# A change to a kernel

A Trainium2 kernel in raw Bass. Each change is traced through the code before it is run; then its result is given, and at the end why.

## The inputs

From the reference program:

~~~python
kernel_name = 'mk_perceiver_d2_seqx_r4_f7acd6'
~~~

The reference program's inputs, by name, type and shape:

~~~text
x: float32 [2, 256, 256]
ctx_1024: float32 [2, 4096, 256]
L0_xattn_Wq: float32 [256, 256]
L0_xattn_bq: float32 [256]
L0_xattn_Wk: float32 [256, 256]
L0_xattn_bk: float32 [256]
L0_attn_Wq: float32 [256, 256]
L0_attn_bq: float32 [256]
L0_attn_Wk: float32 [256, 256]
L0_attn_bk: float32 [256]
L0_attn_Wv: float32 [256, 256]
L0_attn_bv: float32 [256]
L0_attn_Wo: float32 [256, 256]
L0_attn_bo: float32 [256]
L0_attn_beta: float32 [1]
L0_ffn_cn_w1: float32 [256, 256]
L0_ffn_cn_b1: float32 [256]
L0_ffn_cn_w2: float32 [256, 128]
L0_ffn_cn_b2: float32 [128]
L0_ffn_cn_w3: float32 [128, 64]
L0_ffn_cn_b3: float32 [64]
L0_ffn_cn_w4: float32 [64, 1]
L0_ffn_cn_b4: float32 [1]
L0_ffn_gc_w1: float32 [256, 128]
L0_ffn_gc_b1: float32 [128]
L0_ffn_gc_w2: float32 [128, 64]
L0_ffn_gc_b2: float32 [64]
L0_ffn_gc_w3: float32 [64, 1]
L0_ffn_gc_b3: float32 [1]
L0_ffn_adaptive_range: float32 [1]
L1_xattn_Wq: float32 [256, 256]
L1_xattn_bq: float32 [256]
L1_xattn_Wk: float32 [256, 256]
L1_xattn_bk: float32 [256]
L1_xattn_Wv: float32 [256, 256]
L1_xattn_bv: float32 [256]
L1_attn_Q: float32 [16, 64, 256]
L1_attn_K: float32 [16, 64, 256]
L1_attn_VO: float32 [16, 256, 256]
L1_ffn_in_proj_w: float32 [768, 256]
L1_ffn_in_proj_b: float32 [768]
L1_ffn_out_proj_w: float32 [256, 256]
L1_ffn_out_proj_b: float32 [256]
L1_ffn_ln1_g: float32 [256]
L1_ffn_ln1_b: float32 [256]
L1_ffn_ln2_g: float32 [256]
L1_ffn_ln2_b: float32 [256]
L1_ffn_wg: float32 [256, 8]
L1_ffn_w1: float32 [8, 256, 1024]
L1_ffn_b1: float32 [8, 1024]
L1_ffn_w2: float32 [8, 1024, 256]
L1_ffn_b2: float32 [8, 256]
~~~

## The kernel

This version passes the check below. Parts that the changes do not touch are left out, as marked.

~~~python
from contextlib import ExitStack
from itertools import chain
import math
import numpy as np
import concourse.bass as bass
from concourse import mybir
ALU = mybir.AluOpType
ACT = mybir.ActivationFunctionType
AX = mybir.AxisListType
F32 = mybir.dt.float32
F16 = mybir.dt.float16
U32 = mybir.dt.uint32
P = 128
B, SEQ, D = 2, 256, 256
N = B * SEQ
NT = N // P
DC = D // P
KV = 4096
CH = 512
NCH = KV // CH
KT = CH // P
NG = B * NCH
NU = NT
NJ = NU * NCH
SRING = 11
AHEAD = 3
TURN = 2
PRING = 3
EPS = 1e-5
SHIFT = 10 * math.log(2.0)
VO_SCALE = 64.0
SCALES = (1.0 / 32, 1.0 / 16)
# ... lines 33 to 36 left out
FC = FF // P
CYCLES = 3
COLS = ["x_bq0", "x_bq1", "x_bk0", "x_bk1", "y_bq0", "y_bq1", "y_bk0", "y_bk1", "cn_b1_0", "cn_b1_1", "cn_b2",
        "cn_b3", "cn_b4", "gc_b1", "gc_b2", "gc_b3", "beta", "ar", "sgn0", "sgn1", "neghalf"]
COL = {n: i for i, n in enumerate(COLS)}
NORMS = [("x", 0), ("x", 1), ("a", 0), ("f", 0), ("y", 0), ("a", 1), ("f", 1), ("y", 1), ("l", 0), ("l", 1), ("m", 0),
         ("m", 1)]
NORM = {n: i for i, n in enumerate(NORMS)}
POOL_CUTS = NCH
LA_WAIT = 4
def steps_of(order):
    return [(kind, u, c) for kind, u, c0, c1 in order for c in range(c0, c1)]
ORDER = steps_of([step for u in range(0, NU, 2) for step in (
    ("S", u, 0, 8), ("S", u + 1, 0, 3), ("A", u, 0, 4), ("S", u + 1, 3, 8), ("A", u, 4, 8), ("A", u + 1, 0, 8))])
PREP_AT = [0, 1, 2, 3, 4, 5, 6, 8, 11, 14, 16, 23, 25, 27, 29]
SIDE_AT = (
# ... lines 53 to 57 left out
def acc_bank(u):
    return 6 if u % 2 == 0 else 1
def side_banks(what, b=0):
    return (4, 5, 7) if what == "x" else (2, 3, 7) if (what, b) != ("l", 1) else (4, 5, 7)
def side_steps(L, half, steps):
    for _ in range(SIDE_AT[L].count(half)):
        next(steps, None)
def ahead(order, i, n):
    j = i + n
    return order[j][1:] if 0 <= j < len(order) and order[j][0] == "A" else None
def finishes(order, i, n):
    j = i - n
    return order[j][1] if 0 <= j < len(order) and order[j][0] == "A" and order[j][2] == NCH - 1 else None
def build(nc, x, ctx, consts, cols, w_x, w_a, w_ao, b_a, w_f1, w_f2, w_f3, w_f4, w_g1, w_g2, w_g3, w_y, w_yv, b_yv,
          w_l, w_vo, w_in, w_out, rows6, w_gate, w_e1, b_e1, w_e2, b_e2, consts6, out):
    with ExitStack() as stack:
        def sb(name, shape, dt=F32):
            return stack.enter_context(nc.sbuf_tensor(name, shape, dt))
        sems = {}
        def s(name):
            if name not in sems:
                sems[name] = stack.enter_context(nc.semaphore(name))
            return sems[name]
        ps = stack.enter_context(nc.psum_tensor("ps", [P, 8, 512], F32))
        def bank(i, **dims):
            return ps[:, i, :] if not dims else ps[:, i, :].rearrange("p (a b) -> p a b", **dims)
        ctx_nat = sb("ctx_nat", [P, B * KV // P * D])
        ctx_tr = sb("ctx_tr", [P, DC * B * KV])
        arena = sb("arena", [P, 8192])
        work = sb("work", [P, 4096])
        wts = sb("wts", [P, 4224])
        X = sb("X", [P, NT, D])
        pth = sb("pth", [P, 2, CH], F16)
        ptl = sb("ptl", [P, 2, CH], F16)
        qtl = sb("qtl", [P, 2, DC, N], F16)
        const = sb("const", [P, 3, P])
        ident, tri, tris = const[:, 0, :], const[:, 1, :], const[:, 2, :]
# ... lines 95 to 106 left out
        CN = ctx_nat[:, :].bitcast(F16).rearrange("p (t h d) -> p t h d", h=2, d=D)
        CT = ctx_tr[:, :].bitcast(F16).rearrange("p (c h k) -> p c h k", c=DC, h=2)
        S = arena[:, 0:SRING * CH].rearrange("p (n k) -> p n k", n=SRING)
        pt3 = arena[:, SRING * CH:(SRING + 1) * CH].bitcast(F16).rearrange("p (h k) -> p h k", h=2)
        PH, PL = [pth[:, 0], pth[:, 1], pt3[:, 0]], [ptl[:, 0], ptl[:, 1], pt3[:, 1]]
        stage = work[:, 0:2048].rearrange("p (r t d) -> p r t d", r=2, d=D)
        xn = work[:, 2048:2560].rearrange("p (t d) -> p t d", d=D)
        xnT = work[:, 2560:3072].rearrange("p (c n) -> p c n", c=DC)
        qT = work[:, 3072:3584].rearrange("p (c n) -> p c n", c=DC)
        ident16 = work[:, 3584:3648].bitcast(F16)
        on = work[:, 3584:3840]
        onT = work[:, 3840:4096].rearrange("p (c n) -> p c n", c=DC)
        wa = arena[:, 6144:7680].rearrange("p (c n) -> p c n", c=DC)
        wao = arena[:, 7680:8192].rearrange("p (c n) -> p c n", c=DC)
        F2 = work[:, 0:2048].rearrange("p (t f) -> p t f", t=2)
        qk2 = [work[:, 3072:3584], work[:, 2048:2560]]
        v2 = work[:, 3584:4096].rearrange("p (t d) -> p t d", t=2)
        t2 = work[:, 2560:3072]
        s2 = sb("s2", [P, P])
        h1, h2, h3 = work[:, 0:512].rearrange("p (c n) -> p c n", c=2), work[:, 512:768], work[0:64, 768:1024]
        th, cpl, tw = work[:, 1024:1280], work[:, 1280:1536], work[:, 1536:2048].rearrange("p (c n) -> p c n", c=2)
        def cut(a, shape, **dims):
            n = int(np.prod(shape))
            ap = wts[0:P, a:a + n]
            return ap if len(shape) == 1 else ap.rearrange("p (c n) -> p c n", c=shape[0])
        wx = wts[:, 0:1024].rearrange("p (w c n) -> p w c n", w=2, c=DC)
        ba = wts[:, 1024:2048]
        wyv = cut(2048, (DC, D))
        byv = wts[:, 2560:2816]
        wf1 = cut(2816, (DC, D))
        wf2 = cut(3328, (DC, P))
        wf3 = wts[:, 3584:3648]
        wf4 = wts[0:64, 3648:3776]
        wg1 = cut(3776, (DC, P))
        wg2 = wts[:, 4032:4096]
        wg3 = wts[0:64, 4096:4224]
        wl_stage = ctx_nat[:, 0:4096].rearrange("p (j n) -> p j n", j=H5 // 2)
        wl = ctx_nat[:, 4096:8192].bitcast(F16).rearrange("p (j h n) -> p j h n", j=H5 // 2, h=2)
        QK5 = ctx_tr[:, 0:8192].bitcast(F16).rearrange("p (h j i n) -> p h j i n", h=2, j=H5 // 2, i=2)
        xl5 = [a.bitcast(F16).rearrange("p (h t d) -> p h t d", h=2, t=2) for a in (wts[:, 0:512], ctx_tr[:, 12800:13312])]
        xT5 = work[:, 2560:3584].bitcast(F16).rearrange("p (h c n) -> p h c n", h=2, c=DC)
        P5 = ctx_tr[:, 14336:15360].rearrange("p (r t u) -> p r t u", r=2, t=2)
        oT5 = ctx_tr[:, 15360:16384].bitcast(F16).rearrange("p (r h c n) -> p r h c n", r=2, h=2, c=DC)
        vo = arena[:, :].bitcast(F16).rearrange("p (n h c d) -> p n h c d", n=H5, h=2, c=DC)
        vo_stage = work[:, 0:2048].rearrange("p (h c n) -> p h c n", h=4, c=DC)
        nb5, l5 = small[:, 40:44].rearrange("p (r t) -> p r t", r=2), small[:, 44:48].rearrange("p (r t) -> p r t", r=2)
        tail, rest = ctx_tr[:, 12288:16384], arena[:, 4096:8192]
        w1 = ctx_nat[:, :].rearrange("p (e c f) -> p e c f", e=E6, c=DC)
        w2 = [ctx_tr[:, 2048 * e:2048 * e + 2048] if e < 6 else arena[:, 2048 * (e - 6):2048 * (e - 5)] for e in range(E6)]
        w2 = [w.rearrange("p (f n) -> p f n", f=FC) for w in w2]
        w6i = work[:, 0:1536].rearrange("p (c n) -> p c n", c=DC)
        w6o = work[:, 1536:2048].rearrange("p (c n) -> p c n", c=DC)
        r6 = wts[:, 0:2048]
        b6i, b6o, ln1g, ln1b, ln2g, ln2b = (r6[:, a:z] for a, z in ((0, 768), (768, 1024), (1024, 1280), (1280, 1536),
                                                                    (1536, 1792), (1792, 2048)))
        b2r = wts[:, 2816:3840].rearrange("p (g n) -> p g n", g=E6 // 2)
        wgt = wts[:, 3840:3856].rearrange("p (c n) -> p c n", c=DC)
        b1c = wts[:, 3856:3920].rearrange("p (e f) -> p e f", e=E6)
        x0 = tail[:, 0:1024].rearrange("p (t d) -> p t d", t=NT)
        x0T = tail[:, 1024:2048].rearrange("p (c n) -> p c n", c=DC)
        o6 = tail[:, 2048:3072].rearrange("p (t d) -> p t d", t=NT)
        oT6 = tail[:, 3072:4096].rearrange("p (c n) -> p c n", c=DC)
        qkv = ctx_nat[:, 12288:15360].rearrange("p (t n) -> p t n", t=NT)
        prods = [rest[:, 3072:4096], rest[:, 2048:3072]]
        Sm = rest[:, 0:1024].bitcast(F16).rearrange("p (t n) -> p t n", t=NT)
        ST = rest[:, 1024:2048].bitcast(F16).rearrange("p (g n) -> p g n", g=E6 // 2)
        y1 = tail[:, 3072:4096].bitcast(F16).rearrange("p (h t d) -> p h t d", h=2, t=NT)
        disT = tail[:, 2048:3072].rearrange("p (c n) -> p c n", c=DC)
        yy = tail[:, 3072:4096].bitcast(F16).rearrange("p (g h n) -> p g h n", g=E6 // 2, h=2)
        hh = [tail[:, 1024:2048], work[:, 3072:4096]]
        hT = [rest[:, 2048 + 1024 * i:3072 + 1024 * i].rearrange("p (f n) -> p f n", f=FC) for i in range(2)]
        ys = rest[:, 0:256]
        iota, rev, e64 = work[:, 3072:3584], work[:, 3584:3592], work[:, 3592:3600]
        by_batch = lambda a, j: a.rearrange("p c (b t n) -> p c b t n", b=B, t=2)[:, :, :, j, :]
        id16 = s2[:, 0:64].bitcast(F16)
        m_ = work[:, 2560:3072]
        bst4 = m_[:, 0:24].rearrange("p (t k) -> p t k", t=NT)
        mv4 = m_[:, 24:32].rearrange("p (t k) -> p t k", t=NT)
        rstd4, m8, gate, slot, mw, head, over = (m_[:, 32 + 4 * i:36 + 4 * i] for i in range(7))
        sc = m_[:, 64:96].rearrange("p (j l m h) -> p j l m h", j=2, l=2, m=2)
        smx = m_[:, 96:112].rearrange("p (j l h) -> p j l h", j=2, l=2)
        lg, e8, t8, u8 = (m_[:, 128 + 32 * i:160 + 32 * i].rearrange("p (t e) -> p t e", t=NT) for i in range(4))
        oh = m_[:, 256:272].bitcast(F16).rearrange("p (t e) -> p t e", t=NT)
        ones16, tris16 = (m_[:, 288 + 64 * i:352 + 64 * i].bitcast(F16) for i in range(2))
        x_tiles = x.rearrange("(t p) d -> p t d", p=P)
        ctx_tiles = ctx.rearrange("(g t p) d -> g p t d", p=P, t=KT)
        out_tiles = out.rearrange("(t p) d -> p t d", p=P)
        def queries_times_keys(engine, j):
            q = qkv[:, j:NT:2, 0:256].unsqueeze(2).broadcast_to([P, 2, 2, D])
            k = qkv[:, j:NT:2, 256:512].unsqueeze(1).broadcast_to([P, 2, 2, D])
            return engine.tensor_tensor(prods[j].rearrange("p (l m d) -> p l m d", l=2, m=2), q, k, ALU.mult)
        block = stack.enter_context(nc.Block())
        @block.sync
        def _(sp):
# ... lines 201 to 227 left out
            load_w1 = lambda e: sp.dma_start(w1[:, e], w_e1[e].rearrange("(c p) f -> p c f", p=P)).then_inc(s("w1_in%d" % e), 16)
            load_w2 = lambda e: sp.dma_start(w2[e], w_e2[e].rearrange("(f p) d -> p f d", p=P)).then_inc(s("w2_in%d" % e), 16)
            def load_vo(q):
                if q >= 2:
                    sp.wait_ge(s("vo_hi"), 2 * q - 2)
                    sp.wait_ge(s("vo_lo"), 2 * q - 2)
                sp.dma_start(vo_stage[:, 2 * (q % 2):2 * (q % 2) + 2], w_vo[2 * q:2 * q + 2].rearrange("h (c p) n -> p h c n", p=P))\
                    .then_inc(s("vo_in%d" % (q % 2)), 16)
# ... lines 236 to 249 left out
            sp.wait_ge(s("l_proj"), H5)
            sp.dma_start(work[:, 3072:3600], consts6).then_inc(s("w6_in"), 16)
            for e in range(4):
                load_w1(e)
# ... lines 254 to 269 left out
        def _(pe):
            def turn_norm(what, b):
                k = NORM[what, b]
                pe.wait_ge(s("xn"), k + 1)
                if k == 0:
                    pe.wait_ge(s("const_in"), 32)
                for c in range(DC):
                    for t in range(2):
                        mm = pe.transpose(ps[:, side_banks(what, b)[0], (c * 2 + t) * P:(c * 2 + t + 1) * P],
                                          xn[:, t, c * P:(c + 1) * P], ident)
                mm.then_inc(s("xn_turned"), 1)
# ... lines 281 to 352 left out
            def feed_forward(b):
# ... lines 354 to 359 left out
                for i in range(CYCLES):
# ... lines 361 to 378 left out
                    if i == 0:
                        pe.wait_ge(s("f_gs"), 3 * b + 1)
                        pe.matmul(ps[0:64, 7, 1:2], wg2, g1s, start=True, stop=True).then_inc(s("f_g"), 1)
                    yield
                    pe.wait_ge(s("f_h2"), n + 1)
                    pe.matmul(ps[0:64, 3, SEQ:2 * SEQ], wf3, h2, start=True, stop=True).then_inc(s("f_3"), 1)
                    if i == 0:
                        pe.wait_ge(s("f_gs"), 3 * b + 2)
                        pe.wait_ge(s("wrep"), 2)
                        pe.matmul(ps[:, 7, 2:3], wg3, g2s[0:64, :], start=True, stop=True).then_inc(s("f_g"), 1)
                    yield
                    pe.wait_ge(s("f_h3"), n + 1)
                    if i == 0:
                        pe.wait_ge(s("f_gs"), 3 * b + 3)
                    pe.matmul(ps[:, 7, SEQ:2 * SEQ], wf4, h3, start=True, stop=True).then_inc(s("f_4"), 1)
                    yield
                    yield
# ... lines 396 to 401 left out
            def side(b):
                yield from linear_attention(b)
                yield from feed_forward(b)
                yield from project("y", b)
# ... lines 406 to 438 left out
            def turn(L, u, c):
                j = L * NJ + u * NCH + c
                pe.wait_ge(s("exp"), j + 1)
                if j >= 2:
                    pe.wait_ge(s("pt_hi"), j - 1)
                    pe.wait_ge(s("pt_lo"), j - 1)
                else:
                    pe.wait_ge(s("qt_lo"), B)
                for i in range(KT):
                    mm = pe.transpose(ps[:, 4 + j % 2, i * P:(i + 1) * P], S[:, (j) % SRING, i * P:(i + 1) * P], ident)
                mm.then_inc(s("pt"), 1)
# ... lines 450 to 466 left out
            def finish_turn(u):
                pe.wait_ge(s("y_on"), u + 1)
                if u:
                    pe.wait_ge(s("acc_free"), NU + u)
                for c in range(DC):
                    mm = pe.transpose(ps[:, 6, c * P:(c + 1) * P], on[:, c * P:(c + 1) * P], ident)
                mm.then_inc(s("y_onT_ps"), 1)
            def finish_v(u):
                pe.wait_ge(s("y_onT"), u + 1)
                pe.wait_ge(s("wyv_in"), 32)
                for c in range(DC):
                    mm = pe.matmul(ps[:, 6, D:2 * D], onT[:, c, :], wyv[:, c, :], start=(c == 0), stop=(c == DC - 1))
                mm.then_inc(s("y_v"), 1)
# ... lines 480 to 500 left out
            def enter_low_rank():
                yield
                yield
                turn_norm("l", 0)
                for _ in range(1 + H5 // 2):
                    yield
            def low_rank_attention():
# ... lines 508 to 536 left out
                def turn5(i):
                    pe.wait_ge(s("l_norm"), i + 1)
                    if i >= 2:
                        pe.wait_ge(s("l_pt_lo"), i - 1)
                    for u in range(2):
                        for t in range(2):
                            mm = pe.transpose(ps[:, 2 + i % 2, (2 * u + t) * P:(2 * u + t + 1) * P],
                                              P5[:, i % 2, t, u * P:(u + 1) * P], ident)
                    mm.then_inc(s("l_pt"), 1)
# ... lines 546 to 559 left out
                def out5(i):
                    h, b = i % H5, i // H5
                    pe.wait_ge(s("l_ot_lo"), i + 1)
                    pe.wait_ge(s("vo_lo"), h + 1)
                    for t in range(2):
                        for c in range(DC):
                            for n, (oh, vh) in enumerate(((0, 0), (0, 1), (1, 0))):
                                mm = pe.matmul(ps[:, 6 + b, t * D:(t + 1) * D], oT5[:, i % 2, oh, c, t * P:(t + 1) * P],
                                               vo[:, h, vh, c, :], start=(h == 0 and t == 0 and c == 0 and n == 0),
                                               stop=(h == H5 - 1 and c == DC - 1 and n == 2), skip_group_check=True)
                    mm.then_inc(s("l_vo"), 1)
                early = enter_last()
                pe.wait_ge(s("l_lo"), H5)
                pe.wait_ge(s("l_x_lo"), B)
                for i in range(2 * H5 + 4):
# ... lines 575 to 582 left out
                    if i >= H5 + 4:
                        next(early, None)
            def turn_pair(src, j, n0, name):
                for c in range(DC):
                    for b in range(B):
                        mm = pe.transpose(ps[:, n0 + j, (c * 2 + b) * P:(c * 2 + b + 1) * P],
                                          src[:, 2 * b + j, c * P:(c + 1) * P], ident)
                mm.then_inc(s(name), 1)
            def turn_latents(b, to):
                pe.wait_ge(s("xn"), NORM["m", b] + 1)
                for c in range(DC):
                    for t in range(2):
                        mm = pe.transpose(ps[:, to, (c * 2 + t) * P:(c * 2 + t + 1) * P], x0[:, 2 * b + t, c * P:(c + 1) * P], ident)
                mm.then_inc(s("xn_turned"), 1)
# ... lines 597 to 633 left out
            def experts():
# ... lines 635 to 638 left out
                    pe.wait_ge(s("m_yT"), j + 1)
                    for t in (j, 2 + j):
                        for c in range(DC):
                            mm = pe.matmul(ps[:, 6, t * E6:(t + 1) * E6], x0T[:, c, t * P:(t + 1) * P], wgt[:, c, :],
                                           start=(c == 0), stop=(c == DC - 1))
                mm.then_inc(s("m_logit"), 1)
                pe.wait_ge(s("m_oh"), 1)
                pe.wait_ge(s("id16"), 1)
                pe.matmul(ps[:, 7, 0:NT * E6], tris16, oh.rearrange("p t e -> p (t e)"), start=True, stop=False, skip_group_check=True)
                for k in range(1, NT):
                    mm = pe.matmul(ps[:, 7, k * E6:NT * E6], ones16, oh[:, 0:NT - k, :].rearrange("p t e -> p (t e)"),
                                   start=False, stop=(k == NT - 1), skip_group_check=True)
                mm.then_inc(s("m_cum"), 1)
                pe.wait_ge(s("m_y1_lo"), 2)
                pe.wait_ge(s("id16"), 1)
                for t in range(NT):
                    pe.wait_ge(s("m_S"), t + 1)
                    for c in range(DC):
                        for h in range(2):
                            mm = pe.matmul(ps[:, c, :], y1[:, h, t, c * P:(c + 1) * P], Sm[:, t, :], start=(t == 0 and h == 0),
                                           stop=(t == NT - 1 and h == 1))
                        if t == NT - 1:
                            mm.then_inc(s("m_dis_ps"), 1)
                for g in range(E6 // 2):
                    to = ps[:, 2 + g, 0:SEQ].bitcast(F16)
                    for t in range(NT):
                        mm = pe.transpose(to[:, t * P:(t + 1) * P], Sm[:, t, g * P:(g + 1) * P], id16)
                    mm.then_inc(s("m_ST_ps"), 1)
                def hidden(g):
                    if g == 0:
                        pe.wait_ge(s("m_dis"), 2)
                    else:
                        pe.wait_ge(s("m_h"), 2 * g)
                    for e in (2 * g, 2 * g + 1):
                        pe.wait_ge(s("w1_in%d" % e), 16)
                        o = 64 * (e % 2)
                        for f in range(2):
                            for c in range(DC):
                                mm = pe.matmul(ps[o:o + 64, f, :], disT[:, c, e * CAP:(e + 1) * CAP],
                                               w1[:, e, c, f * 512:(f + 1) * 512], start=(c == 0), stop=(c == DC - 1))
                    mm.then_inc(s("m_h_ps"), 1)
                def turn_hidden(g):
                    pe.wait_ge(s("m_h"), 2 * g + 2)
                    if g == 0:
                        pe.wait_ge(s("m_ST"), 4)
                    else:
                        pe.wait_ge(s("m_hT"), 2 * g)
                    for f in range(FC):
                        mm = pe.transpose(ps[:, 2 + f // 4, (f % 4) * P:(f % 4 + 1) * P], hh[g % 2][:, f * P:(f + 1) * P], ident)
                    mm.then_inc(s("m_hT_ps"), 1)
                def down(g):
                    if g:
                        pe.wait_ge(s("m_y"), g)
                    for half, e in ((0, 2 * g), (0, 2 * g + 1), (1, 2 * g), (1, 2 * g + 1)):
                        pe.wait_ge(s("m_hT"), 2 * g + 1 + half)
                        pe.wait_ge(s("w2_in%d" % e), 16)
                        o = 64 * (e % 2)
                        for f in range(half * FC // 2, (half + 1) * FC // 2):
                            mm = pe.matmul(ps[o:o + 64, 4, 0:D], hT[g % 2][:, f, o:o + 64], w2[e][:, f, :],
                                           start=(f == 0), stop=(f == FC - 1), skip_group_check=True)
                    mm.then_inc(s("m_y_ps"), 1)
                def combine(g):
                    pe.wait_ge(s("m_y"), g + 1)
                    for b in range(B):
                        for t in (2 * b, 2 * b + 1):
                            for h in range(2):
                                mm = pe.matmul(ps[:, 6 + b, (t % 2) * D:(t % 2 + 1) * D], ST[:, g, t * P:(t + 1) * P], yy[:, g, h],
                                               start=(g == 0 and t % 2 == 0 and h == 0), stop=(g == E6 // 2 - 1 and h == 1),
                                               skip_group_check=True)
                        if g == E6 // 2 - 1:
                            mm.then_inc(s("m_comb"), 1)
                G = E6 // 2
                hidden(0)
                for g in range(G):
                    turn_hidden(g)
                    if g + 1 < G:
                        hidden(g + 1)
                    down(g)
                    if g:
                        combine(g - 1)
                combine(G - 1)
            first = project("x", 0)
            for _ in range(4):
                next(first)
            prep(0)
            for _ in first:
                pass
            attend(0, chain(project("x", 1), side(0)))
            attend(1, chain(side(1), enter_low_rank()))
            low_rank_attention()
            last_attention()
            experts()
        @block.scalar
        def _(act):
            def project(what, b):
                k = (what == "y") * B + b
                yield
                yield
                yield
                yield
                act.wait_ge(s("px_qt"), k + 1)
                if k >= 2:
                    act.wait_ge(s("score"), (b + 1) * 2 * NCH)
                act.activation(qtl[:, 0, :, b * SEQ:(b + 1) * SEQ], bank(7, a=DC), ACT.Copy).then_inc(s("qt_hi"), 1)
                yield
            def linear_attention(b):
# ... lines 745 to 801 left out
            def side(b):
                yield from linear_attention(b)
                yield from feed_forward(b)
                yield from project("y", b)
            def cut_hi(g):
                act.wait_ge(s("ctx_in%d" % (g % 2)), 16 * (g // 2 + 1))
                act.activation(CN[:, g * KT:(g + 1) * KT, 0, :], stage[:, g % 2], ACT.Copy).then_inc(s("ctx_hi"), 1)
            def prep_out(g):
                act.wait_ge(s("ctT_ps"), g + 1)
                act.activation(CT[:, :, 0, g * CH:(g + 1) * CH],
                               ps[:, 2, :].bitcast(F16).rearrange("p (c k) -> p c k", c=DC), ACT.Copy).then_inc(s("ctT_hi"), 1)
            def exp(L, u, c):
                j = L * NJ + u * NCH + c
                if c == 0:
                    act.wait_ge(s("ebias"), L * NU + u + 1)
                    act.wait_ge(s("score_copied"), L * NJ + (u + 1) * NCH)
                act.activation(S[:, j % SRING, :], S[:, j % SRING, :], ACT.Exp, bias=ebias[:, u:u + 1],
                               scale=SCALES[L], accum_out=ls[:, u, c:c + 1]).then_inc(s("exp"), 1)
            def pt_hi(L, u, c):
                j = L * NJ + u * NCH + c
                act.wait_ge(s("pt"), j + 1)
                if j >= PRING:
                    act.wait_ge(s("av"), j - PRING + 1)
                act.activation(PH[j % PRING], ps[:, 4 + j % 2, :], ACT.Copy).then_inc(s("pt_hi"), 1)
            def score_copy(L, u, c):
                n = L * NJ + u * NCH + c
                act.wait_ge(s("score"), n + 1)
                if n >= SRING:
                    act.wait_ge(s("pt"), n - SRING + 1)
                act.activation(S[:, n % SRING, :], ps[:, n % 2, :], ACT.Copy).then_inc(s("score_copied"), 1)
# ... lines 832 to 849 left out
            def x_hi(b):
                act.wait_ge(s("xn"), NORM["l", b] + 1)
                act.activation(xl5[b][:, 0], xn, ACT.Copy).then_inc(s("l_x_hi"), 1)
            def xT_hi(b):
                act.wait_ge(s("xn_turned"), NORM["l", b] + 1)
                act.activation(xT5[:, 0, :, b * SEQ:(b + 1) * SEQ], bank(side_banks("l", b)[0], a=DC), ACT.Copy).then_inc(s("l_xT_hi"), 1)
            def enter_low_rank():
                yield
                yield
                x_hi(0)
                xT_hi(0)
                yield
                for j in range(H5 // 2):
                    act.wait_ge(s("wl_in%d" % (j // 2)), 16)
                    act.activation(wl[:, j, 0], wl_stage[:, j], ACT.Copy).then_inc(s("wl_hi"), 1)
                    yield
            def low_rank_attention():
                def vo_hi(h):
                    act.wait_ge(s("vo_in%d" % (h // 2 % 2)), 16 * (h // 4 + 1))
                    act.activation(vo_stage[:, h % 4], vo_stage[:, h % 4], ACT.Copy, scale=VO_SCALE).then_inc(s("vo_scaled"), 1)
                    act.wait_ge(s("vo_scaled"), h + 1)
                    act.activation(vo[:, h, 0], vo_stage[:, h % 4], ACT.Copy).then_inc(s("vo_hi"), 1)
                act.wait_ge(s("av"), 2 * NJ)
                for b in range(B):
                    cols = slice(b * SEQ, (b + 1) * SEQ)
                    for j in range(H5 // 2):
                        n = b * (H5 // 2) + j
                        act.wait_ge(s("l_proj"), n + 1)
                        act.activation(QK5[:, 0, j, :, cols], bank(n % 4, a=2), ACT.Copy).then_inc(s("l_hi"), 1)
                        if n == 2:
                            x_hi(1)
                            xT_hi(1)
                        if n in (7, 9, 11):
                            vo_hi((n - 7) // 2)
                def exp5(i):
                    act.wait_ge(s("l_max"), i + 1)
                    if i >= 2:
                        act.wait_ge(s("l_pt"), i - 1)
                    for t in range(2):
                        act.activation(P5[:, i % 2, t, :], ps[:, i % 2, t * SEQ:(t + 1) * SEQ], ACT.Exp, bias=nb5[:, i % 2, t:t + 1],
                                       scale=1.0 / 16, accum_out=l5[:, i % 2, t:t + 1]).then_inc(s("l_exp"), 1)
                def hi5(i):
                    act.wait_ge(s("l_pt"), i + 1)
                    if i >= 2:
                        act.wait_ge(s("l_pv"), i - 1)
                    act.activation(pth[:, i % 2, :], ps[:, 2 + i % 2, :], ACT.Copy).then_inc(s("l_pt_hi"), 1)
                def oT(i):
                    act.wait_ge(s("l_pv"), i + 1)
                    if i >= 2:
                        act.wait_ge(s("l_vo"), i - 1)
                    act.activation(oT5[:, i % 2, 0], bank(4 + i % 2, a=DC), ACT.Copy).then_inc(s("l_ot_hi"), 1)
                for i in range(2 * H5 + 4):
                    if i < 2 * H5:
                        exp5(i)
                    if 0 <= i - 2 < 2 * H5:
                        hi5(i - 2)
                    if 0 <= i - 3 < 2 * H5:
                        oT(i - 3)
                    if i + 3 < H5:
                        vo_hi(i + 3)
            def last_part():
                def y_hi(g):
                    act.wait_ge(s("m_ys"), g + 1)
                    act.activation(yy[:, g, 0], ys, ACT.Copy).then_inc(s("m_y_hi"), 1)
                for j in range(2):
                    act.wait_ge(s("m_sub"), j + 1)
                    act.activation(sc[:, j], sc[:, j], ACT.Exp, scale=HD6 ** -0.5).then_inc(s("m_exp"), 1)
                    act.wait_ge(s("m_oT_ps"), j + 1)
                    act.activation(by_batch(oT6, j), ps[:, 6 + j, :].rearrange("p (c b n) -> p c b n", c=DC, b=B), ACT.Copy)\
                        .then_inc(s("m_oT"), 1)
                for j in range(2):
                    act.wait_ge(s("m_yT_ps"), j + 1)
                    act.activation(by_batch(x0T, j), ps[:, 4 + j, :].rearrange("p (c b n) -> p c b n", c=DC, b=B), ACT.Copy)\
# ... lines 923 to 929 left out
                for g in (0, 2):
                    act.wait_ge(s("m_ST_ps"), g + 1)
                    act.activation(ST[:, g, :], ps[:, 2 + g, 0:SEQ].bitcast(F16), ACT.Copy).then_inc(s("m_ST"), 1)
                for g in range(E6 // 2):
                    act.wait_ge(s("m_h_ps"), g + 1)
# ... lines 935 to 940 left out
            C = lambda name, n=P: col[0:n, COL[name]:COL[name] + 1]
# ... lines 942 to 955 left out
        def _(pool):
            def layernorm(what, b):
                pool.wait_ge(s("var"), NORM[what, b] + 1)
                nh = col[:, COL["neghalf"]:COL["neghalf"] + 1].broadcast_to([P, 2])
                pool.tensor_tensor(rstd[:, :], mv[:, :, 1], nh, ALU.pow).then_inc(s("rstd"), 1)
            def linear_attention(b):
                layernorm("a", b)
                for t in range(2):
                    n = 2 * b + t
                    pool.wait_ge(s("a_soft"), n + 1)
                    f4 = F2[:, t, :].rearrange("p (h a d) -> p h a d", a=D2, d=D2)
                    k4 = qk2[t][:, D:2 * D].rearrange("p (h a) -> p h a", a=D2).unsqueeze(3).broadcast_to([P, H2, D2, D2])
                    v4 = v2[:, t, :].rearrange("p (h d) -> p h d", d=D2).unsqueeze(2).broadcast_to([P, H2, D2, D2])
                    pool.tensor_tensor(f4, k4, v4, ALU.mult).then_inc(s("a_F"), 1)
# ... lines 970 to 996 left out
            queries_times_keys(pool, 1).then_inc(s("m_prod"), 1)
            for k, pair in enumerate((slice(0, NT, 2), slice(1, NT, 2), slice(0, 2), slice(2, 4))):
                pool.wait_ge(s("m_var"), k + 1)
                pool.tensor_tensor(rstd4[:, pair], mv4[:, pair, 1], nh, ALU.pow).then_inc(s("m_rstd"), 1)
        @block.vector
        def _(dve):
            steps = [0]
            def link(ins):
                steps[0] += 1
                ins.then_inc(s("dve_chain"), 1)
                dve.wait_ge(s("dve_chain"), steps[0])
            told = {}
            def publish(ins, name):
                told[name] = told.get(name, 0) + 1
                ins.then_inc(s(name), 1)
                dve.wait_ge(s(name), told[name])
            C = lambda name, n=P: col[0:n, COL[name]:COL[name] + 1]
            def layernorm(what, b, to=None):
                k = NORM[what, b]
                to = xn if to is None else to
                if what == "x":
                    dve.wait_ge(s("x_in%d" % b), 16)
# ... lines 1019 to 1023 left out
                link(last)
                dve.tensor_scalar(mv[:, :, 1], mv[:, :, 1], EPS, None, ALU.add).then_inc(s("var"), 1)
                yield
                dve.wait_ge(s("rstd"), k + 1)
# ... lines 1028 to 1033 left out
            def turned(what, b):
                k = NORM[what, b]
                dve.wait_ge(s("xn_turned"), k + 1)
                dve.tensor_copy(xnT, bank(side_banks(what)[0], a=DC)).then_inc(s("xnT"), 1)
            def project(what, b):
                k = (what == "y") * B + b
# ... lines 1040 to 1047 left out
                for e in range(DC):
                    last = dve.tensor_scalar(qT[:, e, :], ps[:, b1, e * SEQ:(e + 1) * SEQ], C("%s_bq%d" % (what, e)), None, ALU.add)
                last.then_inc(s("qT"), 1)
                yield
# ... lines 1052 to 1057 left out
                dve.wait_ge(s("qt_hi"), k + 1)
                dve.tensor_tensor(qtl[:, 1, :, b * SEQ:(b + 1) * SEQ], bank(b2, a=DC), qtl[:, 0, :, b * SEQ:(b + 1) * SEQ],
                                  ALU.subtract).then_inc(s("qt_lo"), 1)
                yield
            def linear_attention(b):
# ... lines 1063 to 1079 left out
                for t in range(2):
                    dve.wait_ge(s("a_exp"), 2 * b + t + 1)
                    link(dve.tensor_reduce(s2[:, :], heads4(t), AX.X, ALU.add))
                    link(dve.reciprocal(s2[:, :], s2[:, :]))
                    publish(dve.tensor_tensor(heads4(t), heads4(t), s2[:, :].unsqueeze(2).broadcast_to([P, P, D2]), ALU.mult), "a_soft")
# ... lines 1085 to 1087 left out
                for t in range(2):
# ... lines 1089 to 1091 left out
                    t4 = t2.rearrange("p (h a d) -> p h a d", a=D2, d=D2)
                    for half in range(2):
                        hs = slice(half * 32, half * 32 + 32)
                        cum = ps[:, 2 + half, :].rearrange("p (h a d) -> p h a d", a=D2, d=D2)
                        link(dve.tensor_tensor(t4, cum, q4[:, hs, :].unsqueeze(3).broadcast_to([P, 32, D2, D2]), ALU.mult))
                        link(dve.tensor_reduce(v2[:, t, half * P:(half + 1) * P].rearrange("p (h d) -> p h d", d=D2),
                                               t2.rearrange("p (h a d) -> p h d a", a=D2, d=D2), AX.X, ALU.add))
                        yield
                    link(dve.tensor_tensor(t2[:, 0:D], ps[:, 7, 0:D], qk2[t][:, 0:D], ALU.mult))
                    link(dve.tensor_reduce(s2[:, 0:H2], t2[:, 0:D].rearrange("p (h a) -> p h a", a=D2), AX.X, ALU.add))
                    link(dve.reciprocal(s2[:, 0:H2], s2[:, 0:H2]))
                    v3 = v2[:, t, :].rearrange("p (h d) -> p h d", d=D2)
# ... lines 1104 to 1108 left out
                xs = X[:, 2 * b:2 * b + 2, :]
                link(dve.tensor_tensor(xs, xs, bank(3, a=2), ALU.add))
                link(dve.tensor_tensor(xs, xs, ba[:, 768:1024].unsqueeze(1).broadcast_to([P, 2, D]), ALU.add))
                yield
            def feed_forward(b):
# ... lines 1114 to 1120 left out
                dve.wait_ge(s("xnT"), NORM["f", b] + 1)
                dve.tensor_reduce(gsum, xnT, AX.X, ALU.add).then_inc(s("f_sum"), 1)
                yield
                for i in range(CYCLES):
# ... lines 1125 to 1138 left out
                xs = X[:, 2 * b:2 * b + 2, :]
                link(dve.tensor_tensor(xs, xs, bank(2, a=2), ALU.add))
                yield
            def side(b):
                yield from linear_attention(b)
                yield from feed_forward(b)
                yield from project("y", b)
            def cut_lo(g):
                if g >= POOL_CUTS:
                    return
                dve.wait_ge(s("ctx_in%d" % (g % 2)), 16 * (g // 2 + 1))
                dve.wait_ge(s("ctx_hi"), g + 1)
                dve.tensor_tensor(CN[:, g * KT:(g + 1) * KT, 1, :], stage[:, g % 2], CN[:, g * KT:(g + 1) * KT, 0, :],
                                  ALU.subtract).then_inc(s("ctx_lo"), 1)
            def prep_out(g):
                dve.wait_ge(s("ctT_ps"), g + 1)
                dve.tensor_copy(CT[:, :, 1, g * CH:(g + 1) * CH].bitcast(U32),
                                ps[:, 3, :].bitcast(U32).rearrange("p (c k) -> p c k", c=DC)).then_inc(s("ctT_lo"), 1)
            def score_max(L, u, c):
                n = L * NJ + u * NCH + c
                dve.wait_ge(s("score_copied"), n + 1)
                dve.tensor_reduce(mx[:, u, c:c + 1], S[:, n % SRING, :], AX.X, ALU.max).then_inc(s("score_max"), 1)
                if c < NCH - 1:
                    return
                dve.wait_ge(s("score_max"), n + 1)
                link(dve.tensor_reduce(mrow[:, u:u + 1], mx[:, u, :], AX.X, ALU.max))
                link(dve.tensor_scalar(negb[:, u:u + 1], mrow[:, u:u + 1], rq[:, u:u + 1], -SCALES[L], ALU.add, ALU.mult))
                if L:
                    dve.wait_ge(s("exp"), (u + 1) * NCH)
                dve.tensor_tensor(ebias[:, u:u + 1], negb[:, u:u + 1], rqs[:, u:u + 1], ALU.add).then_inc(s("ebias"), 1)
            def pt_lo(L, u, c):
                j = L * NJ + u * NCH + c
                dve.wait_ge(s("pt_hi"), j + 1)
                dve.tensor_tensor(PL[j % PRING], ps[:, 4 + j % 2, :], PH[j % PRING], ALU.subtract).then_inc(s("pt_lo"), 1)
            def finish(L, u):
                dve.wait_ge(s("exp"), L * NJ + (u + 1) * NCH)
                link(dve.tensor_reduce(lsum[:, u:u + 1], ls[:, u, :], AX.X, ALU.add))
                link(dve.reciprocal(rl[:, u:u + 1], lsum[:, u:u + 1]))
                dve.wait_ge(s("av"), L * NJ + (u + 1) * NCH)
# ... lines 1178 to 1181 left out
                else:
                    if u:
                        dve.wait_ge(s("y_onT_ps"), u)
                    link(dve.tensor_scalar(on, ps[:, acc_bank(u), 0:D], rl[:, u:u + 1], None, ALU.mult))
                    dve.scalar_tensor_tensor(on, ps[:, acc_bank(u), D:2 * D], rl[:, u:u + 1], on, ALU.mult, ALU.add).then_inc(s("y_on"), 1)
            def finish_turn(u):
                dve.wait_ge(s("y_onT_ps"), u + 1)
                dve.tensor_copy(onT, ps[:, 6, 0:D].rearrange("p (c n) -> p c n", c=DC)).then_inc(s("y_onT"), 1)
            def finish_v(u):
                dve.wait_ge(s("y_v"), u + 1)
                dve.wait_ge(s("wyv_in"), 32)
                xs = X[:, u, :]
                link(dve.tensor_tensor(xs, xs, ps[:, 6, D:2 * D], ALU.add))
                publish(dve.tensor_tensor(xs, xs, byv, ALU.add), "acc_free")
            def attend(L, side_of):
                order = ORDER
                for i, (kind, u, c) in enumerate(order):
# ... lines 1199 to 1208 left out
                    elif c == NCH - 1:
                        finish(L, u)
                    if L == 1 and finishes(order, i, 1) is not None:
                        finish_turn(finishes(order, i, 1))
                    if L == 1 and finishes(order, i, 2) is not None:
                        finish_v(finishes(order, i, 2))
                    if L == 1 and i + 1 == len(order):
# ... lines 1216 to 1219 left out
                    pass
            def x_lo(b):
                dve.wait_ge(s("l_x_hi"), b + 1)
                dve.tensor_tensor(xl5[b][:, 1], xn, xl5[b][:, 0], ALU.subtract).then_inc(s("l_x_lo"), 1)
            def x_turned(b):
                dve.wait_ge(s("l_xT_hi"), b + 1)
                cols = slice(b * SEQ, (b + 1) * SEQ)
                dve.tensor_tensor(xT5[:, 1, :, cols], bank(side_banks("l", b)[0], a=DC), xT5[:, 0, :, cols], ALU.subtract)\
                    .then_inc(s("xnT"), 1)
            def enter_low_rank():
                yield from layernorm("l", 0)
                yield
                x_turned(0)
                yield
                x_lo(0)
                for _ in range(H5 // 2):
                    yield
            def low_rank_attention():
                dve.wait_ge(s("l_x_lo"), 1)
                for _ in layernorm("l", 1):
                    pass
                for b in range(B):
                    cols = slice(b * SEQ, (b + 1) * SEQ)
                    for j in range(H5 // 2):
                        n = b * (H5 // 2) + j
                        dve.wait_ge(s("l_hi"), n + 1)
                        dve.tensor_tensor(QK5[:, 1, j, :, cols], bank(n % 4, a=2), QK5[:, 0, j, :, cols], ALU.subtract)\
                            .then_inc(s("l_lo"), 1)
                        if n == 2:
                            x_lo(1)
                            x_turned(1)
                def max5(i):
                    dve.wait_ge(s("l_score%d" % (i % 2)), i // 2 + 1)
                    link(dve.tensor_reduce(nb5[:, i % 2, :], bank(i % 2, a=2), AX.X, ALU.max))
                    dve.tensor_scalar(nb5[:, i % 2, :], nb5[:, i % 2, :], -1.0 / 16, None, ALU.mult).then_inc(s("l_max"), 1)
                def lo5(i):
                    dve.wait_ge(s("l_pt_hi"), i + 1)
                    dve.tensor_tensor(ptl[:, i % 2, :], ps[:, 2 + i % 2, :], pth[:, i % 2, :], ALU.subtract)\
                        .then_inc(s("l_pt_lo"), 1)
                def norm5(i):
                    dve.wait_ge(s("l_exp"), 2 * i + 2)
                    link(dve.reciprocal(l5[:, i % 2, :], l5[:, i % 2, :]))
                    for t in range(2):
                        o = dve.tensor_scalar(P5[:, i % 2, t, :], P5[:, i % 2, t, :], l5[:, i % 2, t:t + 1], 1024.0, ALU.mult, ALU.mult)
                    o.then_inc(s("l_norm"), 1)
                def leave(b):
                    dve.wait_ge(s("l_vo"), (b + 1) * H5)
                    xs = X[:, 2 * b:2 * b + 2, :]
                    publish(dve.scalar_tensor_tensor(xs, bank(6 + b, a=2), 1.0 / (1024 * VO_SCALE), xs, ALU.mult, ALU.add), "x5")
                def enter_last():
                    leave(0)
                    yield
                    yield from layernorm("m", 0, x0[:, 0:2, :])
                    yield
                    dve.wait_ge(s("xn_turned"), NORM["m", 0] + 1)
                    dve.tensor_copy(x0T[:, :, 0:SEQ], bank(6, a=DC)).then_inc(s("m_xT"), 1)
                    yield
                    dve.wait_ge(s("w6_in"), 16 * 14)
                    for n in range(4):
                        t, a, z = n // 2, *((0, 512), (512, 768))[n % 2]
                        dve.wait_ge(s("m_qkv0_ps"), n + 1)
                        dve.tensor_tensor(qkv[:, t, a:z], ps[:, 6, 0:z - a], b6i[:, a:z], ALU.add).then_inc(s("m_qkv0"), 1)
                        yield
                early = enter_last()
                def oT_lo(i):
                    dve.wait_ge(s("l_ot_hi"), i + 1)
                    dve.tensor_tensor(oT5[:, i % 2, 1], bank(4 + i % 2, a=DC), oT5[:, i % 2, 0], ALU.subtract)\
                        .then_inc(s("l_ot_lo"), 1)
                for i in range(2 * H5 + 3):
# ... lines 1289 to 1296 left out
                    if i >= H5 + 4:
                        next(early, None)
                leave(1)
            def norm_stats(a, k, tiles):
                for t in tiles:
                    o = dve.bn_stats(bst4[:, t, :], a[:, t, :])
                link(o)
                for t in tiles:
                    o = dve.bn_aggr(mv4[:, t, :], bst4[:, t, :])
                link(o)
                pair = slice(tiles[0], tiles[1] + 1, tiles[1] - tiles[0])
                dve.tensor_scalar(mv4[:, pair, 1], mv4[:, pair, 1], EPS, None, ALU.add).then_inc(s("m_var"), 1)
            def norm_apply(a, k, tiles, g, to, beta):
                for t in tiles:
                    o = dve.scalar_tensor_tensor(a[:, t, :], a[:, t, :], mv4[:, t, 0:1], g, ALU.subtract, ALU.mult)
                link(o)
                dve.wait_ge(s("m_rstd"), k + 1)
                for t in tiles:
                    o = dve.scalar_tensor_tensor(to[:, t, :], a[:, t, :], rstd4[:, t:t + 1], beta(t), ALU.mult, ALU.add)
                return o
            def last_attention():
# ... lines 1318 to 1323 left out
                dve.wait_ge(s("xn_turned"), NORM["m", 1] + 1)
                dve.tensor_copy(x0T[:, :, SEQ:2 * SEQ], bank(3, a=DC)).then_inc(s("m_xT"), 1)
                dve.wait_ge(s("m_qkv0"), 4)
                def qkv_out(j):
                    dve.wait_ge(s("m_qkv_ps"), j + 1)
                    publish(dve.tensor_tensor(qkv[:, 2 + j, :], ps[:, 4 * j:4 * j + 2, :].rearrange("p b n -> p (b n)")[:, 0:768],
                                              b6i, ALU.add), "m_qkv")
                def scores6(j):
                    link(dve.tensor_reduce(sc[:, j].rearrange("p l m h -> p (l m h)"), prods[j].rearrange("p (g d) -> p g d", d=HD6),
                                           AX.X, ALU.add))
                    both = smx[:, j].unsqueeze(2).broadcast_to([P, 2, 2, H6])
                    link(dve.tensor_tensor(smx[:, j], sc[:, j, :, 0, :], sc[:, j, :, 1, :], ALU.max))
                    publish(dve.tensor_tensor(sc[:, j], sc[:, j], both, ALU.subtract), "m_sub")
                def values6(j):
# ... lines 1338 to 1361 left out
                for j in range(2):
                    dve.wait_ge(s("m_out"), j + 1)
                    xs = x0[:, j:NT:2, :]
                    link(dve.tensor_tensor(xs, xs, bank(2 + j, a=2), ALU.add))
                    link(dve.tensor_tensor(xs, xs, b6o.unsqueeze(1).broadcast_to([P, 2, D]), ALU.add))
                    norm_stats(x0, j, (j, 2 + j))
                for j in range(2):
                    publish(norm_apply(x0, j, (j, 2 + j), ln1g, x0, lambda t: ln1b), "m_y1")
            def experts():
# ... lines 1371 to 1376 left out
                link(dve.tensor_copy(lg, ps[:, 6, 0:NT * E6].rearrange("p (t e) -> p t e", t=NT)))
                link(dve.tensor_reduce(m8, lg, AX.X, ALU.max))
                dve.tensor_tensor(e8, lg, by_e(m8), ALU.subtract).then_inc(s("m_sub8"), 1)
                link(dve.tensor_tensor(t8, lg, by_e(m8), ALU.is_equal))
                link(dve.tensor_tensor(t8, t8, by_t(rev), ALU.mult))
                link(dve.tensor_reduce(mw, t8, AX.X, ALU.max))
                publish(dve.tensor_tensor(oh, t8, by_e(mw), ALU.is_equal), "m_oh")
                link(dve.tensor_tensor(u8, oh, by_t(e64), ALU.mult))
                link(dve.tensor_reduce(head, u8, AX.X, ALU.add))
                dve.wait_ge(s("m_cum"), 1)
                link(dve.tensor_tensor(t8, ps[:, 7, 0:NT * E6].rearrange("p (t e) -> p t e", t=NT), oh, ALU.mult))
                link(dve.tensor_reduce(slot, t8, AX.X, ALU.add))
                dve.tensor_scalar(over, slot, float(CAP), 4096.0, ALU.is_ge, ALU.mult)
                link(dve.tensor_tensor(head, slot, head, ALU.add))
                link(dve.tensor_tensor(slot, head, over, ALU.add))
                for t in range(NT):
                    dve.tensor_scalar(Sm[:, t, :], iota, slot[:, t:t + 1], None, ALU.is_equal).then_inc(s("m_S"), 1)
                dve.wait_ge(s("m_exp8"), 1)
                link(dve.tensor_reduce(gate, e8, AX.X, ALU.add))
                link(dve.reciprocal(gate, gate))
                dve.wait_ge(s("m_dis_ps"), 2)
# ... lines 1398 to 1403 left out
                G = E6 // 2
                def h_out(g):
                    dve.wait_ge(s("m_h_ps"), g + 1)
                    dve.wait_ge(s("m_h"), 2 * g + 1)
                    if g >= 2:
                        dve.wait_ge(s("m_hT_ps"), g - 1)
                    dve.tensor_copy(hh[g % 2][:, 512:1024], ps[:, 1, :]).then_inc(s("m_h"), 1)
                def hT_out(g):
                    dve.wait_ge(s("m_hT_ps"), g + 1)
                    for f in range(2):
                        bias = b1c[:, 2 * g:2 * g + 2, 4 * f:4 * f + 4].rearrange("p e f -> p f e").unsqueeze(3)\
                            .broadcast_to([P, 4, 2, 64])
                        dve.tensor_tensor(hT[g % 2][:, 4 * f:4 * f + 4, :].rearrange("p f (e n) -> p f e n", e=2),
                                          ps[:, 2 + f, :].rearrange("p (f e n) -> p f e n", f=4, e=2), bias, ALU.add)\
                            .then_inc(s("m_hT"), 1)
                def y_out(g):
                    dve.wait_ge(s("m_y_ps"), g + 1)
                    publish(dve.tensor_tensor(ys, ps[:, 4, 0:D], b2r[:, g, :], ALU.add), "m_ys")
                    dve.wait_ge(s("m_y_hi"), g + 1)
                    dve.tensor_tensor(yy[:, g, 1], ys, yy[:, g, 0], ALU.subtract).then_inc(s("m_y"), 1)
# ... lines 1424 to 1445 left out
            dve.tensor_scalar(cB, C("ar"), 0.3, None, ALU.mult)
            dve.tensor_scalar(b3h, C("gc_b3"), 0.5, None, ALU.mult).then_inc(s("halves"), 1)
            first = project("x", 0)
            for _ in range(3):
# ... lines 1450 to 1461 left out
def chunked(w):
    return w.reshape(-1, P, w.shape[-1]).transpose(1, 0, 2)
# ... lines 1464 to 1499 left out
def kernel(**inputs):
    import concourse.bacc as bacc
    from concourse.bass_utils import run_bass_kernel_spmd as run
    arrays = lay_out(**{k: np.asarray(v) for k, v in inputs.items()})
    nc = bacc.Bacc("TRN2", target_bir_lowering=False, num_devices=1)
    args = {n: nc.dram_tensor("in_" + n, a.shape, mybir.dt.from_np(a.dtype), kind="ExternalInput").ap() for n, a in arrays.items()}
    out = nc.dram_tensor("out", (N, D), F32, kind="ExternalOutput").ap()
    build(nc, out=out, **args)
    r = run(nc, [{"in_" + n: a for n, a in arrays.items()}], core_ids=[0])
    return r.results[0]["out"].reshape(B, SEQ, D)
~~~

## The check

Each version is built for the chip and then run in the instruction-level simulator with its race detector on. The run must end, and the outputs must be finite and agree with the reference within bounds. A version can fail by a data race, a semaphore race, a deadlock, NaN or inf, wrong values, a read of memory that it has not written, or a refusal by the build. The simulator fills memory that was never written with NaN and refuses most reads of bytes that still belong to an earlier tile.

## Change 1, to the kernel above

~~~diff
--- before.py
+++ after.py
@@ -669,11 +669,13 @@
                         pe.wait_ge(s("m_dis"), 2)
                     else:
                         pe.wait_ge(s("m_h"), 2 * g)
-                    for e in (2 * g, 2 * g + 1):
+                    pair = (2 * g, 2 * g + 1)
+                    for e in pair:
                         pe.wait_ge(s("w1_in%d" % e), 16)
-                        o = 64 * (e % 2)
-                        for f in range(2):
-                            for c in range(DC):
+                    for f in range(2):
+                        for c in range(DC):
+                            for e in pair:
+                                o = 64 * (e % 2)
                                 mm = pe.matmul(ps[o:o + 64, f, :], disT[:, c, e * CAP:(e + 1) * CAP],
                                                w1[:, e, c, f * 512:(f + 1) * 512], start=(c == 0), stop=(c == DC - 1))
                     mm.then_inc(s("m_h_ps"), 1)
@@ -689,13 +691,16 @@
                 def down(g):
                     if g:
                         pe.wait_ge(s("m_y"), g)
-                    for half, e in ((0, 2 * g), (0, 2 * g + 1), (1, 2 * g), (1, 2 * g + 1)):
+                    pair = (2 * g, 2 * g + 1)
+                    for e in pair:
+                        pe.wait_ge(s("w2_in%d" % e), 16)
+                    for half in range(2):
                         pe.wait_ge(s("m_hT"), 2 * g + 1 + half)
-                        pe.wait_ge(s("w2_in%d" % e), 16)
-                        o = 64 * (e % 2)
                         for f in range(half * FC // 2, (half + 1) * FC // 2):
-                            mm = pe.matmul(ps[o:o + 64, 4, 0:D], hT[g % 2][:, f, o:o + 64], w2[e][:, f, :],
-                                           start=(f == 0), stop=(f == FC - 1), skip_group_check=True)
+                            for e in pair:
+                                o = 64 * (e % 2)
+                                mm = pe.matmul(ps[o:o + 64, 4, 0:D], hT[g % 2][:, f, o:o + 64], w2[e][:, f, :],
+                                               start=(f == 0), stop=(f == FC - 1), skip_group_check=True)
                     mm.then_inc(s("m_y_ps"), 1)
                 def combine(g):
                     pe.wait_ge(s("m_y"), g + 1)
@@ -882,10 +887,10 @@
                         if n in (7, 9, 11):
                             vo_hi((n - 7) // 2)
                 def exp5(i):
-                    act.wait_ge(s("l_max"), i + 1)
                     if i >= 2:
                         act.wait_ge(s("l_pt"), i - 1)
                     for t in range(2):
+                        act.wait_ge(s("l_max"), 2 * i + t + 1)
                         act.activation(P5[:, i % 2, t, :], ps[:, i % 2, t * SEQ:(t + 1) * SEQ], ACT.Exp, bias=nb5[:, i % 2, t:t + 1],
                                        scale=1.0 / 16, accum_out=l5[:, i % 2, t:t + 1]).then_inc(s("l_exp"), 1)
                 def hi5(i):
@@ -1250,8 +1255,9 @@
                             x_turned(1)
                 def max5(i):
                     dve.wait_ge(s("l_score%d" % (i % 2)), i // 2 + 1)
-                    link(dve.tensor_reduce(nb5[:, i % 2, :], bank(i % 2, a=2), AX.X, ALU.max))
-                    dve.tensor_scalar(nb5[:, i % 2, :], nb5[:, i % 2, :], -1.0 / 16, None, ALU.mult).then_inc(s("l_max"), 1)
+                    for t in range(2):
+                        dve.tensor_scalar(work[:, 2048:2304], ps[:, i % 2, t * SEQ:(t + 1) * SEQ], -1.0 / 16, 3.0e38, ALU.mult, ALU.min,
+                                          accum_out=nb5[:, i % 2, t:t + 1]).then_inc(s("l_max"), 1)
                 def lo5(i):
                     dve.wait_ge(s("l_pt_hi"), i + 1)
                     dve.tensor_tensor(ptl[:, i % 2, :], ps[:, 2 + i % 2, :], pth[:, i % 2, :], ALU.subtract)\
~~~

### Trace

1. Hunks in diff order.
 - `hidden(g)`: the nest becomes f, c, e. Banks 0 and 1, partitions 0..63 and 64..127. Both `w1_in` waits move in front of all the matmuls.
 - `down(g)`: the nest becomes half, f, e. Bank 4, columns 0..255. Both `w2_in` waits come first.
 - `exp5(i)`: one wait on `l_max` at `i + 1` becomes one per t, at `2 * i + t + 1`. It touches bank i%2, `nb5`, `P5`, `l5`.
 - `max5(i)`: a full-bank `tensor_reduce` with a link, then a scaling, becomes two `tensor_scalar` with `accum_out`. Each dumps into `work[:, 2048:2304]`, and each increments `l_max`.

2. `hidden`, g=0. The waits are `m_dis` 2, `w1_in0` 16 and `w1_in1` 16. Matmuls then run f=0: (c0,e0), (c0,e1), (c1,e0), (c1,e1), and the same for f=1. Does the second start clear the first group's bits? The e=0 output is partitions 0..63 (quadrants 0 and 1), and e=1 is 64..127 (quadrants 2 and 3). The Trainium skill's PSUM page gives the zero region as the bank times the written quadrants, so the start at 64 leaves quadrants 0 and 1 alone. Arithmetic is unchanged. At g=1 the wait is `m_h` 2, and at g=3 it is `m_h` 6. The last mm is f=1, c=1, e=2g+1, and the increment on it follows all others in PE order.

3. Is the group check content with the interleaving? `hidden` carries no `skip_group_check=True`. The old `down` already interleaved e=0 and e=1 groups across halves in one bank, and did carry that flag. Whether the check works per bank or per quadrant is not visible. The hardware rule allows the pattern, so this remains a secondary risk and not a finding.

4. `down`, g=0. The waits are `w2_in0` and `w2_in1` at 16, then `m_hT` 1. f=0..3 alternate e=0 and e=1, then `m_hT` 2, then f=4..7. Start at f=0 and stop at f=7 hold per expert, in disjoint quadrant pairs, with the check skipped. At g=3 the thresholds are `m_hT` 7 and 8. Could the earlier weight wait form a cycle? The shown `hidden` and `turn_hidden` work precedes `down` in both versions. The lines that load the late `w2` are left out. The old `down` needed the second expert's weights before its half-1 work, and `m_y_ps` and the release of `hT` come only after that whole `down`. The only work newly held back is the first half for expert 2g, whose matmuls carry no increment. Nothing can wait on them separately, so no new cycle arises.

5. `max5` values. The first operation gives -x/16, and the second is `ALU.min` with 3.0e38. The wanted bias is -max(x)/16, which equals min(-x/16). If the accumulator folds with op1, nb5 gets exactly that, and 3.0e38 changes nothing. The Trainium skill does not say which operation folds the accumulator for this form. The operands are legal by what is stated: fp32, one tensor input from PSUM, the output in SBUF.

6. Scratch ownership. `work[:, 2048:2304]` is the first half of `xn`. Readers of `xn` for ("l",1) are PE's turn, ACT's `x_hi(1)` and DVE's `x_lo(1)`. DVE waits `l_x_hi` 2 and `l_xT_hi` 2 at n=2. The latter follows `xn_turned`, hence the PE reads. `x_lo(1)` itself is a DVE read with an `l_x_lo` increment. Later `l_lo` work on DVE and PE's `pe.wait_ge(s("l_lo"), H5)` and `pe.wait_ge(s("l_x_lo"), B)` precede the first score, on which `max5(0)` waits. `vo_stage` ends at 2048, `xT5` starts at 2560, and `w6i` and `w6o` end at 2048. `enter_last` normalises into `x0`. No foreign user of the scratch appears in the printed lines.

7. The scratch against itself: t=0 and t=1 of one `max5` write the same 256 columns back to back with no link or wait between. That is an unsynchronised write after write on DVE. The queue is strict FIFO and the words are never read, so the values cannot suffer. Whether the detector objects to it is not stated.

8. Counts of `l_max`. i=0: DVE raises it to 1 and 2, and ACT waits 1 then 2. i=1: 3 and 4 on both sides. i=5: 11 and 12. The last i, 2*H5-1, gives 4*H5-1 and 4*H5. All increments come from DVE in order, so each threshold has one meaning. `exp5` t reads nb5 column t, which is complete at its own increment.

9. The bank during `max5` and `exp5`. Both touch `ps[:, i % 2, ...]`, and the two t halves are columns 0..255 and 256..511 of one 512-word fp32 bank. Is there an order between ACT's t=0 and DVE's t=1? At i=0, DVE issues t=0 on bank 0 and `l_max` becomes 1. DVE goes straight on to t=1, reading bank 0, columns 256..511, on all 128 partitions. ACT's `act.wait_ge(s("l_max"), 2 * i + t + 1)` for t=0 is met at 1, so ACT reads bank 0, columns 0..255, on all 128 partitions. DVE t=1 has no wait on `l_exp`, and ACT t=0 has none on `l_max` 2. The two are unordered in both directions, and they start together.

10. Does the reuse wait close it? At i=2 ACT also waits `l_pt` 1, which concerns iteration 0 and does not mention the present DVE read. At i=1 the pair falls in bank 1, at i=2 in bank 0 again, and at the last i in bank 1. Each iteration has the same open pair. Disjoint columns do not help: the Trainium skill's PSUM page states that a ScalarE read with a VectorE read on one bank and quadrant raises `PSUM_COLLISION`, disjoint columns included, and returns wrong data. The removed form read the whole bank before its only `l_max`, and that full-bank completion kept ACT off the bank.

11. Do other pairs in the printed code avoid this? `lo5` waits `l_pt_hi` i+1 before reading the bank that `hi5` reads. `oT_lo` waits `l_ot_hi`. `score_max` reads the SBUF copy. The split in `exp5` and `max5` is the one changed place where two engines share a bank with no wait between them.

12. Weighing. The expert reorder keeps its sums, with an unresolved group-check risk in `hidden`. The accumulator's fold is plausible as min. The scratch bytes are free apart from the self-overwrite. The ranking fault is the unordered ACT and DVE access to bank i%2, present from i=0 and met in low-rank attention before any expert runs. The forecast is a data race by PSUM bank conflict. The remaining doubt is whether the detector counts two reads.

Verdict before the run: it fails with a data race (chance of passing: 24 in 100).

### Result

The version failed with a data race.

~~~text
RaceCondition: Single-core race (core 0)
WRITE(work) without proper synchronization with prior op WRITE(work) which is DVE instruction #441, but this WRITE is only synchronized with DVE instructions through #440.
Prior Instruction I-6344 : DVE TensorScalarPtr wait:S[l_score0]>=1 out=[dt.float32@work_set+2048:[[4096, 128], [1, 256]], dt.float32@small_set+40:[[64, 128], [1, 1]]] in=[dt.float32@ps_set:[[4096, 128], [1, 256]], -0.0625, 300000000000000000000000000000000000000] op0=AluOpType.mult reverse0=False op1=AluOpType.min reverse1=False apply_transpose=False is_tensor_scalar_addr=False is_scalar_tensor_tensor=False is_tensor_tensor_scan=False negate_second_output=False  update:S[l_max]++1
Current Instruction I-6345 : DVE TensorScalarPtr out=[dt.float32@work_set+2048:[[4096, 128], [1, 256]], dt.float32@small_set+41:[[64, 128], [1, 1]]] in=[dt.float32@ps_set+256:[[4096, 128], [1, 256]], -0.0625, 300000000000000000000000000000000000000] op0=AluOpType.mult reverse0=False op1=AluOpType.min reverse1=False apply_transpose=False is_tensor_scalar_addr=False is_scalar_tensor_tensor=False is_tensor_tensor_scan=False negate_second_output=False  update:S[l_max]++1
~~~

## Trying a fix

Step 7 names the pair: I-6344 and I-6345, both writing `work` from 2048, the latter ordered only through DVE #440. Each write needs a completion wait, as `publish` gives. Step 9's separate bank overlap needs ACT to await both `l_max` counts, since unordered reads collide.

~~~diff
--- before.py
+++ after.py
@@ -890,6 +890,6 @@
                     if i >= 2:
                         act.wait_ge(s("l_pt"), i - 1)
+                    act.wait_ge(s("l_max"), 2 * i + 2)
                     for t in range(2):
-                        act.wait_ge(s("l_max"), 2 * i + t + 1)
                         act.activation(P5[:, i % 2, t, :], ps[:, i % 2, t * SEQ:(t + 1) * SEQ], ACT.Exp, bias=nb5[:, i % 2, t:t + 1],
                                        scale=1.0 / 16, accum_out=l5[:, i % 2, t:t + 1]).then_inc(s("l_exp"), 1)
@@ -1257,6 +1257,6 @@
                     dve.wait_ge(s("l_score%d" % (i % 2)), i // 2 + 1)
                     for t in range(2):
-                        dve.tensor_scalar(work[:, 2048:2304], ps[:, i % 2, t * SEQ:(t + 1) * SEQ], -1.0 / 16, 3.0e38, ALU.mult, ALU.min,
-                                          accum_out=nb5[:, i % 2, t:t + 1]).then_inc(s("l_max"), 1)
+                        publish(dve.tensor_scalar(work[:, 2048:2304], ps[:, i % 2, t * SEQ:(t + 1) * SEQ], -1.0 / 16, 3.0e38,
+                                                  ALU.mult, ALU.min, accum_out=nb5[:, i % 2, t:t + 1]), "l_max")
                 def lo5(i):
                     dve.wait_ge(s("l_pt_hi"), i + 1)
~~~

`publish` makes DVE wait for each dump before the next, across iterations too. Its count and ACT's threshold both reach `2 * i + 2`, and DVE's wait needs nothing from ACT, so no cycle arises. ACT starts only after both bank reads. What remains is the accumulator's fold by min, and the interleaved groups in `hidden`, which carry no `skip_group_check` and run after the point of this failure. These leave a moderate risk. Chance of passing: 77 in 100.

The patched version passed the check.

The pass confirms that the waits in `publish` order the scratch writes. It does not show that ACT's `2 * i + 2` wait was needed, and the patched version was not run on a chip. The patch cures the fault. It gives up ACT's start on one half while DVE reads the other, and back-to-back dumps. "Each write needs a completion wait" is too strong: the two halves could have used disjoint bytes.

## Why change 1 failed

The rule that decides the case comes from the message: an overwrite by DVE of its own earlier write also needs a wait or an explicit drain, even though the queue is FIFO and nothing reads the words. Before the change, `link(...)` on the reduce ordered the scaling that followed, and the single `l_max` increment came after the read of the whole bank.

For the reported pair only the checker objects, since no printed line reads the scratch afterwards. The PSUM page's rule on ScalarE and VectorE reads of one bank and quadrant covers the other hazard, which the moved wait removes. No run shows that hazard.

The trace in hindsight. Right outcome, by a wrong leading cause. Step 12 ranked first the "unordered ACT and DVE access to bank i%2", which no message reports. Step 7 had the reported pair but left it open with "Whether the detector objects to it is not stated". The result settles that: it objects. The hazard of steps 9 and 10 is real by the PSUM page; the patched version lacks it through the `2 * i + 2` wait. The patched version's pass settles steps 3 and 5 for the builder and simulator: the interleaved `hidden` builds and runs, and the min accumulation gives accepted values. Step 4 leaned partly on left-out weight loads; the pass shows no deadlock there.

To carry over. When one vector instruction is split into several that dump unwanted output into a shared scratch, check that each write has its own bytes, or a completion wait or an explicit drain after the previous one, even if nothing reads them. Check too that the wait of a consumer on another engine covers every part that reads the same PSUM bank and quadrant.
